# A change to a kernel

A Trainium2 kernel in raw Bass for eight cores. Each change is traced through the code before it is run; then its result is given, and at the end why.

## The inputs

From the reference program:

~~~python
kernel_name = 'mk_seq_postln_d1_jaxref_1024_54949a'
def setup_inputs(seed: int = 0):
    np.random.seed(seed)
    _w = jnp.asarray
    def _L0_attn_setup():
        import jax, jax.numpy as jnp
        import numpy as np
        DT = 1.0
        N_HEAD = 16
        key = jax.random.key(seed)
        ks = jax.random.split(key, 10)
        B, T, D = (2, 2048, 1024)
        s = 1.0 / np.sqrt(D)
        return {'x': jax.random.normal(ks[0], (B, T, D), dtype=jnp.float32), 'Wq': jax.random.uniform(ks[1], (D, D), jnp.float32, -s, s), 'bq': jnp.zeros((D,), jnp.float32), 'Wk': jax.random.uniform(ks[2], (D, D), jnp.float32, -s, s), 'bk': jnp.zeros((D,), jnp.float32), 'Wv': jax.random.uniform(ks[3], (D, D), jnp.float32, -s, s), 'bv': jnp.zeros((D,), jnp.float32), 'Wo': jax.random.uniform(ks[4], (D, D), jnp.float32, -s, s), 'bo': jnp.zeros((D,), jnp.float32), 'alpha': jnp.float32(0.01)}
    _L0_attn_in = _L0_attn_setup()
    def _L0_ffn_setup():
        import jax, jax.numpy as jnp
        import numpy as np
        BLOCK = 16
        _GRID = jnp.array([0.0, 0.5, 1.0, 1.5, 2.0, 3.0, 4.0, 6.0], dtype=jnp.float32)
        _MID = jnp.array([0.25, 0.75, 1.25, 1.75, 2.5, 3.5, 5.0], dtype=jnp.float32)
        def fp4_quant_dequant(x):
            shape = x.shape
            xb = x.reshape(shape[:-1] + (shape[-1] // BLOCK, BLOCK))
            scale = jnp.max(jnp.abs(xb), axis=-1, keepdims=True) / 6.0
            scale = jnp.maximum(scale, jnp.float32(1e-12))
            xn = xb / scale
            idx = jnp.searchsorted(_MID, jnp.abs(xn))
            q = _GRID[idx] * jnp.sign(xn) * scale
            return q.reshape(shape)
        def fp4_linear(x, w):
            xq = fp4_quant_dequant(x)
            wq = fp4_quant_dequant(w)
            return jnp.einsum('bsk,nk->bsn', xq, wq)
        key = jax.random.key(seed)
        k1, k2, k3, k4 = jax.random.split(key, 4)
        H, I = (1024, 2816)
        x = jax.random.normal(k1, (4, 4096, H), dtype=jnp.float32)
        w_gate = jax.random.normal(k2, (I, H), dtype=jnp.float32) * 0.02
        w_up = jax.random.normal(k3, (I, H), dtype=jnp.float32) * 0.02
        w_down = jax.random.normal(k4, (H, I), dtype=jnp.float32) * 0.02
        return {'x': x, 'w_gate': w_gate, 'w_up': w_up, 'w_down': w_down}
    _L0_ffn_in = _L0_ffn_setup()
    _d = {
        "L0_attn_x": _L0_attn_in["x"],
        "L0_attn_Wq": _L0_attn_in["Wq"],
        "L0_attn_bq": _L0_attn_in["bq"],
        "L0_attn_Wk": _L0_attn_in["Wk"],
        "L0_attn_bk": _L0_attn_in["bk"],
        "L0_attn_Wv": _L0_attn_in["Wv"],
        "L0_attn_bv": _L0_attn_in["bv"],
        "L0_attn_Wo": _L0_attn_in["Wo"],
        "L0_attn_bo": _L0_attn_in["bo"],
        "L0_attn_alpha": _L0_attn_in["alpha"],
        "L0_ffn_w_gate": _L0_ffn_in["w_gate"],
        "L0_ffn_w_up": _L0_ffn_in["w_up"],
        "L0_ffn_w_down": _L0_ffn_in["w_down"],
    }
    _x0 = _d["L0_attn_x"]
    _d["L0_attn_x"] = jax.random.normal(jax.random.fold_in(jax.random.key(seed), 1), (8, 2048, 1024), dtype=_x0.dtype)
    del _x0
    return _d
~~~

## The kernel

This version passes the check below. Parts that the changes do not touch are left out, as marked.

~~~python
import numpy as np
import concourse.bass as bass
import concourse.mybir as mybir
from concourse.bass_utils import run_bass_kernel_spmd
from contextlib import ExitStack
F32 = mybir.dt.float32
BF16 = mybir.dt.bfloat16
U16 = mybir.dt.uint16
AF = mybir.ActivationFunctionType
ALU = mybir.AluOpType
AX = mybir.AxisListType
T = 2048
D = 1024
NP = 8
NTT = T // 128
NCT = D // 128
QC = 512
NQC = T // QC
I_FF = 2816
HF = I_FF // 2
NIT = I_FF // 128
EPS = 1e-5
S_MUL = 2.0 ** 63 / 6.0
S_MIN = 1e-12 * 2.0 ** 63
X_MUL = (1.0 - 2.0 ** -24) * 2.0 ** -63
Q_MUL = 2.0 ** 63
class Sem:
    def __init__(self, nc, es, name):
        self.h = es.enter_context(nc.semaphore(name))
        self.n = 0
class Tok:
    def __init__(self, sem, at, seq):
        self.sem = sem
        self.at = at
        self.seq = seq
        self.val = None
class Prog:
    ENGS = ("tensor", "vector", "scalar", "gpsimd", "sync")
    def __init__(self):
        self.ops = {e: [] for e in self.ENGS}
        self.own = {}
        self.seq = 0
    def op(self, eng, at, fn, waits=(), sem=None, k=1, signal=True):
        self.seq += 1
        if sem is None and signal:
            sem = self.own[eng]
        tok = Tok(sem, at, self.seq) if sem is not None else None
        waits = [t for t in waits if t is not None]
        for t in waits:
            assert (t.at, t.seq) < (at, self.seq), (eng, t.at, at)
        self.ops[eng].append((at, self.seq, fn, waits, sem, k, tok))
        return tok
    def finish(self):
        for eng in self.ENGS:
            self.ops[eng].sort(key=lambda o: (o[0], o[1]))
            for (_, _, _, _, sem, k, tok) in self.ops[eng]:
                if sem is not None:
                    sem.n += k
                    tok.val = sem.n
    def emit(self, eng, e):
        done = {}
        for (_, _, fn, waits, sem, k, _) in self.ops[eng]:
# ... lines 63 to 73 left out
def build_program():
    nc = bass.Bass("TRN2", target_bir_lowering=False)
    dram = lambda n, s, dt=F32, kind="ExternalInput": nc.dram_tensor(n, s, dt, kind=kind).ap()
# ... lines 77 to 101 left out
    with es:
        for e, n in (("tensor", "sT"), ("vector", "sV"), ("scalar", "sA"), ("gpsimd", "sG")):
            p.own[e] = Sem(nc, es, n)
        sem = lambda n: Sem(nc, es, n)
        sems = lambda n, k: [Sem(nc, es, f"{n}{i}") for i in range(k)]
        BASE = 16384
        KB = 1024
        def sb(name, cols, dt, off):
            size = cols * (4 if dt == F32 else 2)
            assert off % 32 == 0 and BASE + off + size <= 229344, (name, off, size)
            return nc.alloc_sbuf_tensor_at(name, [128, cols], dt, offset=BASE + off).ap()
        O_C = 0
        O_X = 17 * KB
        O_AT = O_X + 32 * KB
        O_R1 = O_AT + 32 * KB
        O_R2 = O_R1 + 44 * KB
        O_EV = O_R2 + 48 * KB
        O_QZ = O_EV + 10 * KB
# ... lines 120 to 123 left out
        nhalf = sb("nhalf", 1, F32, O_C + 128)
# ... lines 125 to 134 left out
        VW = NTT * 4 * 144
        Vt = [sb("V0", VW, BF16, O_R1 + 16 * KB), sb("V1", VW, BF16, O_R2)]
        VV = [v.rearrange("p (k n d) -> p k n d", n=4, d=144) for v in Vt]
        KT = [sb("KT0", T, BF16, O_R1 + 34 * KB), sb("KT1", T, BF16, O_R2 + 18 * KB)]
        QR = [[sb(f"Q{i}{n}", QC, BF16, o + n * KB) for n in range(4)]
              for i, o in enumerate((O_R2 + 22 * KB, O_R2 + 26 * KB, O_R1 + 38 * KB))]
        PTR = 5
        PT = [sb(f"PT{i}", 2 * QC, BF16, O_R2 + (30 + 2 * i) * KB) for i in range(PTR)]
        SD = [sb(f"SD{i}", 2 * QC, F32, O_R2 + (40 + 4 * i) * KB) for i in range(2)]
# ... lines 144 to 146 left out
        cD = sb("cD", 8, F32, O_C + 192)
        cR = sb("cR", 8, F32, O_C + 224)
# ... lines 149 to 153 left out
        ring = [sb(f"ring{i}", D, F32, O_X + 4 * KB * i) for i in range(4)]
        wo = sb("wos", NCT * D, BF16, O_X + 16 * KB).rearrange("p (c d) -> p c d", d=D)
        wdT = sb("wdT", NIT * D, BF16, O_X + 20 * KB).rearrange(
            "p (q i d) -> p q i d", i=NIT, d=128)
# ... lines 158 to 160 left out
        O_Z = O_R1 + 88 * KB
# ... lines 162 to 165 left out
        hqT = [sb(f"hqT{i}", I_FF, BF16, O_Z + 26624 + 5632 * i).rearrange(
            "p (i t) -> p i t", t=128) for i in range(2)]
        wrow = [sb(f"wrow{i}", D, F32, O_QZ + 4 * KB * i) for i in range(5)] + ring
        W_SLOT = [5, 6, 7, 8] + [(0, 1, 2, 3, 4, 5)[k % 6] for k in range(NTT - 4)]
        assert O_QZ == O_Z + 14 * KB
        stat2 = sb("stat2", 64, F32, O_C + 3 * KB)
# ... lines 172 to 176 left out
        ps = es.enter_context(nc.psum_tensor("ps", [128, 4096], F32)).ap()
# ... lines 178 to 182 left out
        TE, DV, AC, PO, SP = "tensor", "vector", "scalar", "gpsimd", "sync"
        op = p.op
        def quant_chain(src, xn, o, F, r, s):
            nb = F // 16
            blk = lambda a: a.rearrange("p (b k) -> p b k", k=16)
            bc = lambda a: a.unsqueeze(2).broadcast_to([128, nb, 16])
            r, s = r[:, 0:nb], s[:, 0:nb]
            hi = xn.bitcast(U16)[:, 1::2]
            u = o.bitcast(U16)
            k = F / 1024.0
            return [
                (1.22 * k, lambda e: e.tensor_reduce(
                    out=r, in_=blk(src), axis=AX.X, op=ALU.max, apply_absolute_value=True)),
                (0.22, lambda e: e.tensor_scalar(
                    out=s, in0=r, scalar1=S_MUL, scalar2=S_MIN, op0=ALU.mult, op1=ALU.max)),
                (0.56 * k, lambda e: e.reciprocal(out=r, in_=s)),
                (1.23 * k, lambda e: e.scalar_tensor_tensor(
                    out=blk(xn), in0=blk(src), scalar=X_MUL, in1=bc(r),
                    op0=ALU.mult, op1=ALU.mult)),
                (0.69 * k, lambda e: e.tensor_scalar(
                    out=u, in0=hi, scalar1=32.0, scalar2=None, op0=ALU.add)),
                (0.43 * k, lambda e: e.tensor_scalar(
                    out=u, in0=u, scalar1=0xFFC0, scalar2=None, op0=ALU.bitwise_and)),
                (1.23 * k, lambda e: e.scalar_tensor_tensor(
                    out=blk(o), in0=blk(o), scalar=Q_MUL, in1=bc(s),
                    op0=ALU.mult, op1=ALU.mult)),
            ]
# ... lines 210 to 213 left out
        def load_x(c, a):
            t_x[c] = op(PO, a, lambda e: e.dma_start(
                out=xT[:, c], in_=xT_h[c].rearrange("p (c t) -> p c t", t=QC)),
                sem=d_x[c], k=16)
        def load_qk(hp, a, free):
            s = hp % 2
            for w, h in ((0, wq_h), (1, wk_h)):
                t_w[hp] = op(PO, a, lambda e, w=w, h=h: e.dma_start(
                    out=wqk[s][w], in_=h[hp].rearrange("p (c m) -> p c m", m=128)),
                    [free], sem=d_w[s], k=16)
        def load_v(g, a, free):
            t_v[g] = op(PO, a, lambda e: e.dma_start(
                out=wvs, in_=wv_h[g].rearrange("p (c m) -> p c m", m=512)),
                [free], sem=d_v, k=16)
# ... lines 228 to 266 left out
        t2 = op(DV, -95.5, lambda e: e.scalar_tensor_tensor(
            out=tab, in0=tab, scalar=-1.0, in1=tab, op0=ALU.mult, op1=ALU.max), [t_i])
        t3 = op(AC, -95, lambda e: e.activation(
            out=tab, in_=tab, func=AF.Exp, scale=aneg[:, 0:1]), [t1, t2])
# ... lines 271 to 288 left out
        NU = len(units)
        def at(u, j):
            return 16 * u + j
# ... lines 292 to 297 left out
        BUF = [(j - (j > 7)) % 2 for j in range(16)]
        durs = []
        def dv(a, dur, fn, waits):
            durs.append((a, dur))
            return op(DV, a, fn, waits)
        first_jobs = []
        for c in range(NQC):
# ... lines 305 to 328 left out
        PB, DB = 4, 5
# ... lines 330 to 339 left out
        def put_proj(job, keys, bi=PB):
# ... lines 341 to 398 left out
            if kind == "V" and g == 0 and tt == NTT - 1:
                load_v(1, ke + 0.1, tok)
        def score(u, kt, half, n, q0, q1, out, a, need, signal):
            hp, r0 = units[u][0], 64 * half
            return op(TE, a, lambda e: e.matmul(
                out=out, lhsT=KT[hp % 2][r0:r0 + 64, kt * 128:(kt + 1) * 128],
                rhs=QR[u % 3][n][r0:r0 + 64, q0:q1], start=True, stop=True,
                tile_position=(r0, 0)), need, signal=signal)
        def put_score(u, j, nominal):
# ... lines 408 to 431 left out
            if st[0] == "N":
                order = (1, 0) if j % 4 == 0 else (0, 1)
                for half in order:
                    tk = score(u, st[1], half, n, 0, 512, pt[:, half * 512:half * 512 + 512],
                               k0, need if half == order[0] else [], half == order[1])
            else:
                q0 = 256 if j == 3 else 0
                for i, k in enumerate(st[1:]):
                    for half in range(2):
                        c0 = 512 * half + 256 * i
                        tk = score(u, k, half, n, q0, q0 + 256, pt[:, c0:c0 + 256], k0,
                                   need if i + half == 0 else [], i + half == 2)
            s_tok[(u, j)] = (tk, k0)
            free_at[buf] = 1e9
            if j % 4 == 1:
                n = b // 2
                old = sd_exp[n]
                km = max(k0 + 0.3, old.at + 0.02 if old is not None else -1e9)
                x0 = 128 * (1 - b % 2)
                f = dv(km, 0.69, lambda e: e.tensor_tensor(
                    out=SD[n][:, 512 * (b % 2):512 * (b % 2) + 512].rearrange(
                        "p (h q) -> p h q", h=2),
                    in0=dt.rearrange("p (h q) -> p h q", h=2),
                    in1=toep[:, x0:x0 + 256].unsqueeze(1).broadcast_to([128, 2, 256]),
                    op=ALU.mult), [tok, t_tab, old, t_bo if u == 0 else None])
                bfree[DB] = ([f], km)
                s_tok[(u, 8 * n + 7)] = (f, km)
            slot_last[hp] = tk
            q_last[u] = tk
# ... lines 461 to 465 left out
        ex_last = [-50.0]
        av_at = [-50.0]
        def put_exp(u, j):
            hp, qc = units[u]
            st = steps[u][j]
            exp_put.add((u, j))
            tok, a0 = s_tok[(u, j)]
            k0 = max(ex_last[0] + 0.02, at(u, j) + 1.0, a0 + 0.05)
            ri = pt_n[0] % PTR
            pt_n[0] += 1
            if pt_free[ri] is not None:
                k0 = max(k0, pt_free[ri].at + 0.02)
            ex_last[0] = k0
            need = [tok, pt_free[ri], t_tab]
            if st[0] == "D":
                f = op(AC, k0, lambda e: e.activation(
                    out=PT[ri], in_=SD[j // 8], func=AF.Exp), need)
                sd_exp[j // 8] = f
            else:
                src = sc_ps[BUF[j]]
                if st[0] == "N":
                    m = 4 * qc - st[1] - 1 if st[1] < 4 * qc else st[1] - 4 * qc - 4
                    scl = (sclB if st[1] < 4 * qc else sclA)[:, m:m + 1]
                    f = op(AC, k0, lambda e: e.activation(
                        out=PT[ri], in_=src, func=AF.Exp, scale=scl), need)
                else:
                    for i in range(2):
                        m = 1 - i if j == 3 else i
                        scl = (sclB if j == 3 else sclA)[:, m:m + 1]
                        part = lambda t, i=i: t.rearrange("p (h q) -> p h q", h=2)[
                            :, :, 256 * i:256 * i + 256]
                        f = op(AC, k0, lambda e, scl=scl, part=part: e.activation(
                            out=part(PT[ri]), in_=part(src), func=AF.Exp, scale=scl),
                            need if i == 0 else [], signal=i == 1)
                free_tok[BUF[j]], free_at[BUF[j]] = [f], k0
            g = hp // 4
            first, last = j == 0, j == 15
            need = [f] + [v_tok[(g, k)] for k in st[1:]] + [t_one if u == 0 and first else None]
            ka = max([k0 + (1.5 if first else 0.5), av_at[0] + 0.02]
                     + [t.at + 0.02 for t in need if t is not None])
            if first and u > 0:
                need = need + evac[u - 1]
                ka = max([ka] + [t.at + 0.02 for t in evac[u - 1]])
            if st[0] == "N":
                prods = [(h, st[1], 512 * h, 0, 512) for h in range(2)]
            else:
                q0 = 256 if j in (3, 15) else 0
                prods = [(h, k, 512 * h + 256 * i if st[0] == "F" else 256 * h + 512 * i, q0, 256)
                         for i, k in enumerate(st[1:]) for h in range(2)]
            for i, (h, k, c0, q0, w) in enumerate(prods):
                tok = op(TE, ka, lambda e, h=h, k=k, c0=c0, q0=q0, w=w: e.matmul(
                    out=ps_ab[h][:, q0:q0 + w], lhsT=VV[g][:, k, hp % 4, 8 * h:8 * h + 128],
                    rhs=PT[ri][:, c0:c0 + w], start=first, stop=j > 12,
                    skip_group_check=True), need if i == 0 else [], signal=i == len(prods) - 1)
            av_at[0] = ka
            pt_free[ri] = tok
            av_last[hp] = tok
            if last:
                put_norm(u, ka, tok)
        d_n1 = sem("dN1")
        d_n2 = sem("dN2")
        d_n3 = sem("dN3")
        d_n4 = sem("dN4")
        recip = [None]
        def put_norm(u, ka, av):
            hp, qc = units[u]
            s = u % 2
            ev = []
            for half in range(2):
                ev.append(dv(ka + 0.1 + 0.01 * half, 0.68, lambda e, half=half: e.tensor_copy(
                    out=AVs[s][half], in_=ps_ab[half]), [av, norm.get(u - 2)]))
            evac[u] = ev
            for half, row in enumerate((64, 56)):
                t1 = op(PO, ka + 0.5, lambda e, half=half, row=row: e.dma_start(
                    out=den_d[s:s + 1, half * QC:(half + 1) * QC],
                    in_=AVs[s][half][row:row + 1, :]), ev, sem=d_n1, k=16)
            t2 = op(PO, ka + 0.6, lambda e: e.dma_start(
                out=cD, in_=den_d[s].rearrange("(p j) -> p j", j=8)), [t1, recip[0]],
                sem=d_n2, k=16)
            t3 = dv(ka + 5.5, 0.15, lambda e: e.reciprocal(out=cR, in_=cD), [t2, rec_st[0]])
            recip[0] = t3
            t4 = op(PO, ka + 5.6, lambda e: e.dma_start(
                out=rec_d[s].rearrange("(p j) -> p j", j=8), in_=cR), [t3], sem=d_n3, k=16)
            rec_st[0] = t4
            for half in range(2):
                t5 = op(PO, ka + 5.7, lambda e, half=half: e.dma_start(
                    out=recD[64 * half:64 * half + 64, :],
                    in_=rec_d[s:s + 1, half * QC:(half + 1) * QC].broadcast_to([64, QC])),
                    [t4, norm.get(u - 1)], sem=d_n4, k=16)
            km = ka + 14.0 if u < NU - 1 else ka + 14.0 + 9.0
            for half in range(2):
                lo = slice(64 * half, 64 * half + 64)
                norm[u] = dv(km + 0.1 * half, 0.68, lambda e, half=half, lo=lo: e.tensor_tensor(
                    out=attnT[lo, hp, qc * QC:(qc + 1) * QC], in0=AVs[s][half][lo, :],
                    in1=recD[lo, :], op=ALU.mult), [t5])
        rec_st = [None]
        for i, job in enumerate(first_jobs):
            put_proj(job, [-48.0 + 2.0 * i] * 8, bi=(4, 5, 0, 1, 2, 3)[i % 6])
        for i in range(2):
            free_tok[i] = bfree[2 * i][0] + bfree[2 * i + 1][0]
            free_at[i] = max(bfree[2 * i][1], bfree[2 * i + 1][1])
        exps = [(u, j) for u in range(NU) for j in range(16)]
        xi = 0
        def drain(cond):
            nonlocal xi
            while cond():
                put_exp(*exps[xi])
                xi += 1
        seq = []
        for u in range(NU):
            for j in range(16):
                if steps[u][j][0] != "D":
                    seq.append((at(u, j) - 0.98, "S", u, j))
            n = len(jobs[u])
            for i, job in enumerate(jobs[u]):
                b_ = at(u, 4 * (i * 4 // n) + 0.6)
                seq.append((b_, "P", job, [b_ + x for x in (0, 0, 0, 1, 1, 1, 2, 2)]))
        seq.sort(key=lambda t: t[0])
        for nominal, kind, a_, b_ in seq:
            if kind == "P":
                put_proj(a_, b_)
            else:
                drain(lambda: free_at[BUF[b_]] > 1e8
                      or a_ > 0 and b_ % 4 == 0 and (a_ - 1, 8 * (b_ // 8) + 7) not in exp_put)
                put_score(a_, b_, nominal)
        drain(lambda: xi < len(exps))
        A_END = ex_last[0] + 4.0
        t_attn = [norm[u] for u in range(NU - 4, NU)]
        wg_r = wg_h.rearrange("(n q) c -> n q c", q=128)
        wu_r = wu_h.rearrange("(n q) c -> n q c", q=128)
        wd_r = wd_h.rearrange("(n q) i -> n q i", q=128)
        chunks = []
        for n in range(NIT):
            chunks.append((wg_r[n], wgs_d[n], D))
            chunks.append((wu_r[n], wus_d[n], D))
        for n in range(8):
            for h in range(2):
                chunks.append((wd_r[n, :, h * HF:(h + 1) * HF],
                               wds_d[n, :, h * HF:(h + 1) * HF], HF))
        d_wl = sems("dWL", 2)
        d_wt = sems("dWT", 2)
        d_ws = sems("dWS", 2)
        U_US, P_US = 1.27, 0.95
        t_of = lambda a: a * U_US if a > 0 else a * P_US
        k_of = lambda t: t / U_US if t > 0 else t / P_US
        durs.sort()
        def fill_gaps(slack):
            t, i, out, ka = t_of(-18.0), 0, [], -18.0
            while i < len(durs) and durs[i][0] <= ka:
                i += 1
            for _, _, F in chunks:
                for d, _ in quant_chain(wst[0][:, 0:F], wst[0][:, 0:F], wqo[0][:, 0:F], F, qr, qs):
                    while i < len(durs) and t + d > t_of(durs[i][0]) + slack:
                        t = max(t, t_of(durs[i][0])) + durs[i][1]
                        ka = durs[i][0]
                        i += 1
                    nk = durs[i][0] if i < len(durs) else 1e9
                    ka = max(ka + 1e-5, min(k_of(t), nk - 0.005))
                    out.append((ka, k_of(t)))
                    t += d
            return out, k_of(t)
        for slack in (0.2, 0.4, 0.6, 0.8, 1.0, 1.5, 2.0, 3.0, 5.0, 8.0):
            places, q_end = fill_gaps(slack)
# ... lines 629 to 634 left out
        def w_load(k, a):
            src, _, F = chunks[k]
            loads[k] = op(SP, a, lambda e: e.dma_start(out=wst[k % 2][:, 0:F], in_=src),
                          [w_read.get(k - 2), t_x[3] if k < 2 else None],
                          sem=d_wl[k % 2], k=16)
        w_load(0, -40.0)
        w_load(1, -39.9)
        prev = None
        for k, (src, dst, F) in enumerate(chunks):
            s = k % 2
            x = wst[s][:, 0:F]
            o = wqo[s][:, 0:F]
            for n, (dur, fn) in enumerate(quant_chain(x, x, o, F, qr, qs)):
                need = [prev]
                if n == 0:
                    need.append(loads[k])
                if n == 4:
                    need.append(w_tr.get(k - 2))
                prev = op(DV, nxt[0], fn, need)
                nxt = next(places, (nxt[0] + 1e-5, q_end))
                cur = nxt[0]
                if n == 4:
                    w_read[k] = prev
                    if k + 2 < len(chunks):
                        w_load(k + 2, cur)
            t3 = wtr[s][:, 0:F].rearrange("p (c i) -> p c i", i=128)
            w_tr[k] = op(SP, cur + 0.1, lambda e, t3=t3, o=o: e.dma_start_transpose(
                out=t3, in_=o), [prev, w_st.get(k - 2)], sem=d_wt[s], k=16)
            w_st[k] = op(SP, cur + 5.0, lambda e, dst=dst, s=s, F=F: e.dma_start(
                out=dst, in_=wtr[s][:, 0:F]), [w_tr[k]], sem=d_ws[s], k=16)
        W_DONE = cur + 5.0
        t_ws = [w_st[len(chunks) - 2], w_st[len(chunks) - 1]]
        t_wgu = [w_st[2 * NIT - 2], w_st[2 * NIT - 1]]
        assert W_DONE < A_END, (W_DONE, A_END, slack)
        X0 = A_END + 10.0
        SLOT = 0.222
        gate = t_attn + [prev] + t_ws + [av_last[NP - 1]]
        pe_gate = list(free_tok[0]) + list(free_tok[1])
        started = set()
        def fop(eng, a, fn, waits=(), sem=None, k=1, signal=True):
            waits = list(waits)
            if eng not in started:
                started.add(eng)
                waits += gate if eng == SP else pe_gate
            return op(eng, a, fn, waits, sem=sem, k=k, signal=signal)
        d_wo = sem("dWO")
        t_pj = proj_last["all"]
        t_wo = op(PO, at(30, 9), lambda e: e.dma_start(
            out=wo, in_=wo_h.rearrange("p (c d) -> p c d", d=D)), [t_pj], sem=d_wo, k=16)
        SEG = [(0, 4), (4, 4), (8, 3), (11, 4), (15, 4), (19, 3)]
        d_wg = sems("dWG", 6)
        d_wu = sems("dWU", 6)
        t_wg, t_wu = {}, {}
        wgs_r = wgs_d.rearrange("n p x -> p n x")
        wus_r = wus_d.rearrange("n p x -> p n x")
        flat = lambda a: a.rearrange("p n c i -> p n (c i)")
        for c, (n0, nn) in enumerate(SEG):
            a, was = ((at(30, 1), [t_pj]), (at(24, 5), [v_tok[(1, NTT - 1)]]),
                      (at(25, 5), [av_last[3]]), (at(26, 5), [av_last[3]]),
                      (at(28, 9), [av_last[3], slot_last[6]]),
                      (at(30, 5), [slot_last[6], q_last[29]]))[c]
            t_wg[c] = op(SP, a, lambda e, n0=n0, nn=nn: e.dma_start(
                out=flat(wgT[:, n0:n0 + nn]), in_=wgs_r[:, n0:n0 + nn, :]),
                was + t_wgu, sem=d_wg[c], k=16)
        d_rl = sems("dRL", 4)
        d_rs = sems("dRS", 4)
        d_wl2 = sems("dYL", 9)
        d_ws2 = sems("dYS", 9)
        d_xt = sems("dXT", 2)
        d_ht = [sems("dHTa", 2), sems("dHTb", 2)]
        d_wdl = sems("dWDL", 2)
        x_r = x_h.rearrange("(t p) d -> t p d", p=128)
        x1_r = x1_d.rearrange("(t p) d -> t p d", p=128)
        out_r = out_h.rearrange("(t p) d -> t p d", p=128)
        dve = [X0]
        queue = []
        fchain = [prev]
        class Chain:
            def __init__(self, ready, ops, done):
                self.ready = ready
                self.ops = ops
                self.toks = []
                self.done = done
                self.end = None
            def step(self):
                dur, fn, extra = self.ops[len(self.toks)]
                a = max(dve[0], self.ready)
                tk = fop(DV, a, fn, [self.toks[-1] if self.toks else fchain[0]] + extra())
                fchain[0] = tk
                self.toks.append(tk)
                dve[0] = a + dur
                if len(self.toks) == len(self.ops):
                    self.end = dve[0]
                    queue.remove(self)
                    self.done(tk, dve[0])
        def fill(until):
            while queue:
                c = queue[0]
                a = max(dve[0], c.ready)
                if a + c.ops[len(c.toks)][0] * 0.5 > until:
                    return
                c.step()
        def urgent(t, dur, fn, waits):
            fill(t)
            a = max([t, dve[0]] + [w.at + 0.001 for w in waits if w is not None])
            tk = fop(DV, a, fn, waits)
            dve[0] = a + dur
            return tk, a + dur
        def force(c, n):
            while len(c.toks) < n:
                queue[0].step()
        junk_tok = [None]
        ln_n = [0]
        def layer_norm(x, t, tk):
            st = 8 * (ln_n[0] % 8)
            ln_n[0] += 1
            c = lambda i: stat[:, st + i:st + i + 1]
            a1 = fop(AC, t, lambda e: e.activation(
                out=junk, in_=x, func=AF.Identity, accum_out=c(0)), [tk, junk_tok[0]])
            a2 = fop(AC, t + 0.01, lambda e: e.activation(
                out=junk, in_=x, func=AF.Square, accum_out=c(1)), [a1])
            junk_tok[0] = a2
            t += 2.2
            ts = lambda o, i, m, b_: (lambda e: e.tensor_scalar(
                out=c(o), in0=c(i), scalar1=m, scalar2=b_, op0=ALU.mult, op1=ALU.add))
            tt = lambda o, i, j, f: (lambda e: e.tensor_tensor(
                out=c(o), in0=c(i), in1=j, op=f))
            g1 = fop(PO, t, ts(2, 0, -1.0 / D, 0.0), [a2])
            g2 = fop(PO, t, ts(3, 1, 1.0 / D, EPS), [g1])
            g3 = fop(PO, t, tt(4, 2, c(2), ALU.mult), [g2])
            g4 = fop(PO, t, tt(5, 3, c(4), ALU.subtract), [g3])
            g5 = fop(PO, t, tt(6, 5, nhalf, ALU.pow), [g4])
            g6 = fop(PO, t, tt(7, 2, c(6), ALU.mult), [g5])
            n = fop(AC, t + 2.4, lambda e: e.activation(
                out=x, in_=x, func=AF.Identity, scale=c(6), bias=c(7)), [g6])
            return n, t + 3.7
        ln_w = [0]
        ln_done = [None] * 4
# ... lines 773 to 793 left out
        y_free = [(None, 0.0), (None, 0.0)]
        y_n = [0]
        pe = [X0]
        w_free = {i: None for i in range(9)}
        x1_st = {}
        w_last = [None]
        def job_w(tt):
            s = W_SLOT[tt]
            row = wrow[s]
            if tt < 4:
                a = at(30, 1)
                ld = op(SP, a, lambda e: e.dma_start(out=row, in_=x_r[tt]),
                        [t_pj], sem=d_wl2[s], k=16)
            else:
                a = max(X0 - 8.0, pe[0] - 12.0,
                        w_free[s].at + 0.01 if w_free[s] else 0.0)
                ld = op(SP, a, lambda e: e.dma_start(out=row, in_=x_r[tt]),
                        [w_free[s]] if w_free[s] else [prev] + t_ws, sem=d_wl2[s], k=16)
            y = y_n[0] % 2
            y_n[0] += 1
            t0 = max(pe[0], y_free[y][1] + 0.01, a + 0.1)
            ya = ps_y[y]
            need = [t_wo, y_free[y][0], norm[NU - 4 + tt // 4], t_bo]
            for c in range(2):
                fop(TE, t0, lambda e, c=c: e.matmul(
                    out=ya[:, c * 512:(c + 1) * 512], lhsT=one33[0:33, :],
                    rhs=bo33[0:33, c * 512:(c + 1) * 512], start=True, stop=False),
                    need if c == 0 else [], signal=False)
            for i in range(NCT):
                for c in range(2):
                    last = i == NCT - 1 and c == 1
                    tk = fop(TE, t0, lambda e, i=i, c=c: e.matmul(
                        out=ya[:, c * 512:(c + 1) * 512],
                        lhsT=attnT[:, i, tt * 128:(tt + 1) * 128],
                        rhs=wo[:, i, c * 512:(c + 1) * 512],
                        start=False, stop=(i == NCT - 1)), [], signal=last)
            pe[0] = t0 + 18 * SLOT
            w_last[0] = tk
            rt, t = urgent(pe[0] + 0.05, 1.25, lambda e: e.tensor_tensor(
                out=row, in0=ya, in1=row, op=ALU.add), [tk, ld])
            y_free[y] = (rt, t)
            nt, t = layer_norm_w(row, rt)
            sv = fop(PO, t + 0.1, lambda e: e.dma_start(out=x1_r[tt], in_=row),
                     [nt], sem=d_ws2[s], k=16)
            x1_st[tt] = (sv, t + 3.5)
            w_free[s] = sv
        ring_n = [0]
        ring_user = [None, None, None]
        def take_ring():
            s = ring_n[0] % 3
            ring_n[0] += 1
            old = ring_user[s]
            if old is None:
                return s, w_free[6 + s]
            if isinstance(old, Chain):
                force(old, 5)
                return s, old.toks[4]
            return s, old
        x1_chain = {}
        x1q_tr = {}
        xt_last = {}
        xt_at = {}
        def start_x1(tt, t):
            s, fr_ = take_ring()
            row = ring[1 + s]
            sv, ts = x1_st[tt]
            a = max(t, ts - 2.0, fr_.at + 0.01, sv.at + 0.01)
            ld = fop(SP, a, lambda e: e.dma_start(out=row, in_=x1_r[tt]),
                     [fr_, sv], sem=d_rl[s], k=16)
            q = tt % 2
            if tt >= 2:
                force(x1_chain[tt - 2], 7)
            def done_(tok, t_):
                b_ = max([t_ + 0.05] + ([xt_last[tt - 2].at + 0.01] if tt >= 2 else []))
                x1q_tr[tt] = fop(SP, b_, lambda e: e.dma_start_transpose(
                    out=x1qT[q], in_=x1q[q]), [tok, xt_last.get(tt - 2)],
                    sem=d_xt[q], k=16)
                xt_at[tt] = b_ + 6.0
            ch = quant_chain(row, row, x1q[q], D, fr, fs)
            ex = [lambda: [ld], lambda: [], lambda: [], lambda: [],
                  lambda: [x1q_tr.get(tt - 2)], lambda: [], lambda: []]
            c = Chain(max(a, ts) + 5.0, [(d, f, x) for (d, f), x in zip(ch, ex)], done_)
            queue.append(c)
            x1_chain[tt] = c
            ring_user[s] = c
        g_n = [0]
        h_n = [0]
        h_chain = [None, None, None]
        silu_tok, mul_tok = {}, {}
        hq_tr = {}
        hq_at = {}
        hcs = {}
        d_last = {}
        def segment(tt, ci, xt):
            n0, nn = SEG[ci]
            n_ = g_n[0]
            g_n[0] += 1
            g = n_ % 2
            F = nn * 128
            half = ci // 3
            c0 = (n0 - 11 * half) * 128
            if ci % 3 == 0:
                h_n[0] += 1
                if h_chain[(h_n[0] - 1) % 3] is not None:
                    force(h_chain[(h_n[0] - 1) % 3], 5)
            hs = (h_n[0] - 1) % 3
            t0 = pe[0]
            for k_, (wT, pst, tw) in enumerate(((wgT, ps_g, t_wg), (wuT, ps_u, t_wu))):
                for i in range(NCT):
                    need = []
                    if i == 0:
                        need = [xt, tw[ci], silu_tok.get(n_ - 2) if k_ == 0
                                else mul_tok.get(n_ - 2)]
                        t0 = max([t0] + [w.at + 0.001 for w in need if w is not None])
                    last = i == NCT - 1
                    tk = fop(TE, t0, lambda e, i=i, wT=wT, pst=pst: e.matmul(
                        out=pst[g][:, 0:F], lhsT=x1qT[tt % 2][:, i, :],
                        rhs=wT[:, n0:n0 + nn, i, :], start=(i == 0),
                        stop=(i == NCT - 1)), need, signal=last)
                if k_ == 0:
                    tg = tk
                t0 += 8 * SLOT * F / 512
            pe[0] = t0
            mo = mul_tok.get(n_ - 2)
            si = fop(AC, max(t0 - 8 * SLOT * F / 512 + 0.05, mo.at + 0.01 if mo else 0),
                     lambda e: e.activation(
                out=sg[g][:, 0:F], in_=ps_g[g][:, 0:F], func=AF.Silu), [tg, mo])
            silu_tok[n_] = si
            ch_ = h_chain[hs]
            old = [ch_.toks[4]] if ch_ is not None else gate + list(w_free.values())
            mu, t = urgent(t0 + 0.05, 0.68 * F / 512, lambda e: e.tensor_tensor(
                out=hb[hs][:, c0:c0 + F], in0=sg[g][:, 0:F], in1=ps_u[g][:, 0:F],
                op=ALU.mult), [tk, si] + old)
            mul_tok[n_] = mu
            if ci % 3 == 2:
                idx = 2 * tt + half
                q = idx % 2
                def done_(tok, t_):
                    fr_ = d_last.get(tt - 2)
                    b_ = max(t_ + 0.05, fr_.at + 0.01 if fr_ else 0.0)
                    hq_tr[idx] = fop(SP, b_, lambda e: e.dma_start_transpose(
                        out=hqT[tt % 2][:, 11 * half:11 * half + 11, :], in_=hq[q]),
                        [tok, fr_], sem=d_ht[half][tt % 2], k=16)
                    hq_at[idx] = b_ + 8.0
                cc = quant_chain(hb[hs], hb[hs], hq[q], HF, fr, fs)
                ex = [lambda: [mu], lambda: [], lambda: [], lambda: [],
                      lambda: [hq_tr.get(idx - 2)], lambda: [], lambda: []]
                c = Chain(t, [(d, f, x) for (d, f), x in zip(cc, ex)], done_)
                queue.append(c)
                h_chain[hs] = c
                hcs[idx] = c
            return tk
        def job_g(tt):
            force(x1_chain[tt], 7)
            if tt >= 2:
                force(hcs[2 * tt - 3], 7)
            pe[0] = max(pe[0], xt_at[tt])
            for ci in range(6):
                tk = segment(tt, ci, x1q_tr[tt])
            xt_last[tt] = tk
        t_wd = []
        out_last = {}
        def job_d(tt):
            force(hcs[2 * tt + 1], 7)
            pe[0] = max(pe[0], hq_at[2 * tt + 1])
            s, fr_ = take_ring()
            row = ring[1 + s]
            a = max(pe[0] - 6.0, fr_.at + 0.01)
            ld = fop(SP, a, lambda e: e.dma_start(out=row, in_=x1_r[tt]),
                     [fr_, x1_st[tt][0]], sem=d_rl[s], k=16)
            y = y_n[0] % 2
            y_n[0] += 1
            ya = ps_y[y]
            t0 = max(pe[0], y_free[y][1] + 0.01, a + 0.1)
            for it in range(NIT):
                for c in range(2):
                    last = it == NIT - 1 and c == 1
                    tk = fop(TE, t0, lambda e, it=it, c=c: e.matmul(
                        out=ya[:, c * 512:(c + 1) * 512], lhsT=hqT[tt % 2][:, it, :],
                        rhs=wdT[:, 4 * c:4 * c + 4, it, :],
                        start=(it == 0), stop=(it == NIT - 1)),
                        [hq_tr[2 * tt], hq_tr[2 * tt + 1], y_free[y][0]] + t_wd
                        if it == 0 and c == 0 else [], signal=last)
            pe[0] = t0 + 44 * SLOT
            d_last[tt] = tk
            rt, t = urgent(pe[0] + 0.05, 1.25, lambda e: e.tensor_tensor(
                out=row, in0=ya, in1=row, op=ALU.add), [tk, ld])
            y_free[y] = (rt, t)
            nt, t = layer_norm(row, t + 0.05, rt)
            sv = fop(PO, t + 0.1, lambda e: e.dma_start(out=out_r[tt], in_=row),
                     [nt], sem=d_rs[s], k=16)
            ring_user[s] = sv
            out_last[s] = sv
        for tt in range(NTT):
            job_w(tt)
            if tt >= 9 and tt % 2 or tt == 14:
                c = (9, 11, 13, 14, 15).index(tt)
                for c in ((c,), (c, c + 1))[tt == 15]:
                    n0, nn = SEG[c]
                    t_wu[c] = fop(SP, pe[0] - 2.0 + 0.1 * c, lambda e, n0=n0, nn=nn: e.dma_start(
                        out=flat(wuT[:, n0:n0 + nn]), in_=wus_r[:, n0:n0 + nn, :]),
                        gate, sem=d_wu[c], k=16)
            if tt == 4:
                start_x1(0, pe[0])
            if tt == 6:
                start_x1(1, pe[0])
        wd_s = wds_d.rearrange("q p x -> p q x")
        for h in range(2):
            t_wd.append(fop(SP, pe[0] + 0.2, lambda e, h=h: e.dma_start(
                out=wdT[:, 4 * h:4 * h + 4].rearrange("p q i d -> p q (i d)"),
                in_=wd_s[:, 4 * h:4 * h + 4, :]), [w_last[0]], sem=d_wdl[h], k=16))
        LAG = 1
        for tt in range(NTT + LAG):
            if tt < NTT:
                job_g(tt)
                if tt + 2 < NTT:
                    start_x1(tt + 2, pe[0] - 10.0)
            if tt >= LAG:
                job_d(tt - LAG)
        END = pe[0] + 100.0
        for r in sorted(out_last):
            op(SP, END, lambda e, r=r: e.wait_ge(d_rs[r].h, d_rs[r].n), [], signal=False)
        p.finish()
        with nc.Block() as block:
            @block.tensor
            def _(e):
                p.emit("tensor", e)
            @block.vector
            def _(e):
                p.emit("vector", e)
            @block.scalar
            def _(e):
                p.emit("scalar", e)
            @block.gpsimd
            def _(e):
                p.emit("gpsimd", e)
            @block.sync
            def _(e):
                p.emit("sync", e)
    return nc
def kernel(L0_attn_x, L0_attn_Wq, L0_attn_bq, L0_attn_Wk, L0_attn_bk,
           L0_attn_Wv, L0_attn_bv, L0_attn_Wo, L0_attn_bo, L0_attn_alpha,
# ... lines 1036 to 1038 left out
    B = x.shape[0]
    def pairs(w):
        return f32(np.asarray(w).T.reshape(NCT, 128, NP, 128).transpose(2, 1, 0, 3)
                   .reshape(NP, 128, NCT * 128))
    ins = {
# ... lines 1044 to 1050 left out
        "bv_b": f32(np.tile(np.asarray(L0_attn_bv).reshape(1, D), (128, 1))),
        "bo_b": f32(np.asarray(L0_attn_bo).reshape(1, D)),
        "alpha_b": f32(np.tile(np.asarray(L0_attn_alpha).reshape(1, 1), (128, 1))),
# ... lines 1054 to 1056 left out
    in_maps = [dict(ins, x=f32(x[b]),
                    xT=f32(x[b].T.reshape(NCT, 128, NQC, QC).transpose(2, 1, 0, 3)
                           .reshape(NQC, 128, NCT * QC))) for b in range(B)]
    res = run_bass_kernel_spmd(nc, in_maps, core_ids=list(range(B)))
    out = np.stack([res.results[b]["out"] for b in range(B)], axis=0)
    return out.astype(np.float32)
~~~

## The check

Each version is built for the chip and then run in the instruction-level simulator with its race detector on. The run must end, and the outputs must be finite and agree with the reference within bounds. A version can fail by a data race, a semaphore race, a deadlock, NaN or inf, wrong values, a read of memory that it has not written, or a refusal by the build. The simulator fills memory that was never written with NaN and refuses most reads of bytes that still belong to an earlier tile.

## Change 1, to the kernel above

~~~diff
--- before.py
+++ after.py
@@ -501,7 +501,7 @@
             g = hp // 4
             first, last = j == 0, j == 15
             need = [f] + [v_tok[(g, k)] for k in st[1:]] + [t_one if u == 0 and first else None]
-            ka = max([k0 + (1.5 if first else 0.5), av_at[0] + 0.02]
+            ka = max([k0 + (2.6 if first else 0.5), av_at[0] + 0.02]
                      + [t.at + 0.02 for t in need if t is not None])
             if first and u > 0:
                 need = need + evac[u - 1]
@@ -542,17 +542,18 @@
             t2 = op(PO, ka + 0.6, lambda e: e.dma_start(
                 out=cD, in_=den_d[s].rearrange("(p j) -> p j", j=8)), [t1, recip[0]],
                 sem=d_n2, k=16)
-            t3 = dv(ka + 5.5, 0.15, lambda e: e.reciprocal(out=cR, in_=cD), [t2, rec_st[0]])
+            kr = ka + 8.0 if u < NU - 1 else ka + 19.0
+            t3 = dv(kr, 0.15, lambda e: e.reciprocal(out=cR, in_=cD), [t2, rec_st[0]])
             recip[0] = t3
-            t4 = op(PO, ka + 5.6, lambda e: e.dma_start(
+            t4 = op(PO, kr + 0.1, lambda e: e.dma_start(
                 out=rec_d[s].rearrange("(p j) -> p j", j=8), in_=cR), [t3], sem=d_n3, k=16)
             rec_st[0] = t4
             for half in range(2):
-                t5 = op(PO, ka + 5.7, lambda e, half=half: e.dma_start(
+                t5 = op(PO, kr + 0.2, lambda e, half=half: e.dma_start(
                     out=recD[64 * half:64 * half + 64, :],
                     in_=rec_d[s:s + 1, half * QC:(half + 1) * QC].broadcast_to([64, QC])),
                     [t4, norm.get(u - 1)], sem=d_n4, k=16)
-            km = ka + 14.0 if u < NU - 1 else ka + 14.0 + 9.0
+            km = ka + 18.0 if u < NU - 1 else ka + 33.0
             for half in range(2):
                 lo = slice(64 * half, 64 * half + 64)
                 norm[u] = dv(km + 0.1 * half, 0.68, lambda e, half=half, lo=lo: e.tensor_tensor(
@@ -701,6 +702,7 @@
         d_wl2 = sems("dYL", 9)
         d_ws2 = sems("dYS", 9)
         d_xt = sems("dXT", 2)
+        d_fin = sems("dFin", 2)
         d_ht = [sems("dHTa", 2), sems("dHTb", 2)]
         d_wdl = sems("dWDL", 2)
         x_r = x_h.rearrange("(t p) d -> t p d", p=128)
@@ -876,6 +878,9 @@
             queue.append(c)
             x1_chain[tt] = c
             ring_user[s] = c
+        HB_WAS = ((), (0,), (0, 1))
+        HQ_WAS = ((1, 2), (2,))
+        HQT_WAS = ((3, 4), (4,))
         g_n = [0]
         h_n = [0]
         h_chain = [None, None, None]
@@ -920,7 +925,7 @@
                 out=sg[g][:, 0:F], in_=ps_g[g][:, 0:F], func=AF.Silu), [tg, mo])
             silu_tok[n_] = si
             ch_ = h_chain[hs]
-            old = [ch_.toks[4]] if ch_ is not None else gate + list(w_free.values())
+            old = [ch_.toks[4]] if ch_ is not None else gate + [w_free[i] for i in HB_WAS[hs]]
             mu, t = urgent(t0 + 0.05, 0.68 * F / 512, lambda e: e.tensor_tensor(
                 out=hb[hs][:, c0:c0 + F], in0=sg[g][:, 0:F], in1=ps_u[g][:, 0:F],
                 op=ALU.mult), [tk, si] + old)
@@ -931,13 +936,16 @@
                 def done_(tok, t_):
                     fr_ = d_last.get(tt - 2)
                     b_ = max(t_ + 0.05, fr_.at + 0.01 if fr_ else 0.0)
+                    was = [w_free[i] for i in HQT_WAS[tt % 2]] if tt < 2 else []
                     hq_tr[idx] = fop(SP, b_, lambda e: e.dma_start_transpose(
                         out=hqT[tt % 2][:, 11 * half:11 * half + 11, :], in_=hq[q]),
-                        [tok, fr_], sem=d_ht[half][tt % 2], k=16)
+                        [tok, fr_] + was, sem=d_ht[half][tt % 2], k=16)
                     hq_at[idx] = b_ + 8.0
                 cc = quant_chain(hb[hs], hb[hs], hq[q], HF, fr, fs)
                 ex = [lambda: [mu], lambda: [], lambda: [], lambda: [],
-                      lambda: [hq_tr.get(idx - 2)], lambda: [], lambda: []]
+                      lambda: [hq_tr.get(idx - 2)] + (
+                          [w_free[i] for i in HQ_WAS[q]] if idx < 2 else []),
+                      lambda: [], lambda: []]
                 c = Chain(t, [(d, f, x) for (d, f), x in zip(cc, ex)], done_)
                 queue.append(c)
                 h_chain[hs] = c
@@ -965,17 +973,29 @@
             y_n[0] += 1
             ya = ps_y[y]
             t0 = max(pe[0], y_free[y][1] + 0.01, a + 0.1)
-            for it in range(NIT):
-                for c in range(2):
-                    last = it == NIT - 1 and c == 1
-                    tk = fop(TE, t0, lambda e, it=it, c=c: e.matmul(
-                        out=ya[:, c * 512:(c + 1) * 512], lhsT=hqT[tt % 2][:, it, :],
-                        rhs=wdT[:, 4 * c:4 * c + 4, it, :],
-                        start=(it == 0), stop=(it == NIT - 1)),
-                        [hq_tr[2 * tt], hq_tr[2 * tt + 1], y_free[y][0]] + t_wd
-                        if it == 0 and c == 0 else [], signal=last)
+            final = tt == NTT - 1
+            order = [(it, c) for it in range(NIT) for c in range(2)]
+            if final:
+                order = [(it, c) for c in range(2) for it in range(NIT)]
+            tks = []
+            for it, c in order:
+                need = []
+                if (it, c) == (0, 0):
+                    need = [hq_tr[2 * tt], y_free[y][0]] + t_wd
+                elif (it, c) == (NIT // 2, 0):
+                    need = [hq_tr[2 * tt + 1]]
+                last = it == NIT - 1 and (c == 1 or final)
+                tk = fop(TE, t0, lambda e, it=it, c=c: e.matmul(
+                    out=ya[:, c * 512:(c + 1) * 512], lhsT=hqT[tt % 2][:, it, :],
+                    rhs=wdT[:, 4 * c:4 * c + 4, it, :],
+                    start=(it == 0), stop=(it == NIT - 1)), need, signal=last)
+                if last:
+                    tks.append(tk)
             pe[0] = t0 + 44 * SLOT
             d_last[tt] = tk
+            if final:
+                last_rows(row, ya, tks, ld, t0)
+                return
             rt, t = urgent(pe[0] + 0.05, 1.25, lambda e: e.tensor_tensor(
                 out=row, in0=ya, in1=row, op=ALU.add), [tk, ld])
             y_free[y] = (rt, t)
@@ -984,6 +1004,34 @@
                      [nt], sem=d_rs[s], k=16)
             ring_user[s] = sv
             out_last[s] = sv
+        def last_rows(row, ya, tks, ld, t0):
+            hv = lambda a, h: a[:, 512 * h:512 * h + 512]
+            c = lambda i, j=1: stat2[:, i:i + j]
+            st = []
+            for h in range(2):
+                rt, t = urgent(t0 + 22 * SLOT * (h + 1), 0.63, lambda e, h=h: e.tensor_tensor(
+                    out=hv(row, h), in0=hv(ya, h), in1=hv(row, h), op=ALU.add), [tks[h], ld])
+                tk, t = urgent(t, 0.75, lambda e, h=h: e.bn_stats(
+                    out=c(6 * h, 6), in_=hv(row, h)), [rt])
+                st.append(tk)
+            tk, t = urgent(t, 0.21, lambda e: e.bn_aggr(out=c(12, 2), in_=c(0, 12)), st)
+            tk, t = urgent(t, 0.15, lambda e: e.tensor_scalar(
+                out=c(0), in0=c(12), scalar1=-1.0, scalar2=None, op0=ALU.mult), [tk])
+            tk, t = urgent(t, 0.15, lambda e: e.tensor_scalar(
+                out=c(1), in0=c(13), scalar1=EPS, scalar2=None, op0=ALU.add), [tk])
+            tk = fop(PO, t + 0.05, lambda e: e.tensor_tensor(
+                out=c(14), in0=c(1), in1=nhalf, op=ALU.pow), [tk])
+            tk = fop(PO, t + 0.06, lambda e: e.tensor_tensor(
+                out=c(15), in0=c(0), in1=c(14), op=ALU.mult), [tk])
+            t += 1.0
+            n0 = fop(AC, t + 0.05, lambda e: e.activation(
+                out=hv(row, 0), in_=hv(row, 0), func=AF.Identity, scale=c(14), bias=c(15)), [tk])
+            n1, _ = urgent(t + 0.05, 0.6, lambda e: e.tensor_scalar(
+                out=hv(row, 1), in0=hv(row, 1), scalar1=c(14), scalar2=c(15),
+                op0=ALU.mult, op1=ALU.add), [tk])
+            for h, n in enumerate((n0, n1)):
+                fop((PO, SP)[h], t + 1.0, lambda e, h=h: e.dma_start(
+                    out=hv(out_r[NTT - 1], h), in_=hv(row, h)), [n], sem=d_fin[h], k=16)
         for tt in range(NTT):
             job_w(tt)
             if tt >= 9 and tt % 2 or tt == 14:
@@ -1013,6 +1061,8 @@
         END = pe[0] + 100.0
         for r in sorted(out_last):
             op(SP, END, lambda e, r=r: e.wait_ge(d_rs[r].h, d_rs[r].n), [], signal=False)
+        for f in d_fin:
+            op(SP, END, lambda e, f=f: e.wait_ge(f.h, f.n), [], signal=False)
         p.finish()
         with nc.Block() as block:
             @block.tensor
~~~

### Trace

1. The hunks, in order.
 - `put_exp`: the first AV matmul key goes from `k0 + 1.5` to `k0 + 2.6`.
 - `put_norm`: `kr` places the reciprocal, the `rec_d` store and the `recD` broadcast. `km` becomes `ka + 18.0`, or `ka + 33.0` for the last unit.
 - `d_fin`: two new semaphores.
 - `HB_WAS`, `HQ_WAS`, `HQT_WAS`: the waits on all of `w_free` are split over `hb`, `hq`, `hqT`.
 - `job_d`: the second-half transpose wait moves to `it == 11`; the last row tile runs column half by column half.
 - `last_rows`: new tail using `stat2`, `ps_y` halves, `row` halves and two stores.
 - The end waits on `d_fin`.

2. First AV key. Keys only sort each queue, and `op` asserts every waited token has a smaller (at, seq). Thus every wait points backwards in one global order, and no cycle of queue order and waits can form. At j=0, ka = k0+2.6; j=1 and j=2 follow at +0.02 steps; j=3 is back at k0+0.5. The `PT` ring has five slots, so exp j=5 reuses the slot of j=0, and `k0 = max(k0, pt_free[ri].at + 0.02)` keeps the key later. `evac[u-1]` is still waited for.

3. `put_norm` in the middle. Units lie about 16 keys apart. With ka'=0 and ka=16: t2 at 16.6 waits for the old t3 at 8.0; t3 at 24.0 waits for the old t4 at 8.1; t5 at 24.2 waits for `norm[u-1]` at 18.1; evac of u+1 at 32.1 waits for `norm[u-1]` at 18.1. All keys rise. `cD` is guarded by `recip[0]`, `cR` by `rec_st[0]`, `recD` by `norm.get(u - 1)`. `rec_d[s]` is rewritten for u+2 only after t3(u+2) on the vector queue, which follows `norm[u]`, and that waited for t5(u). The shared counters keep one unit's pair of increments behind the previous unit's waits.

4. The last unit. t3 is at ka+19, t5 at ka+19.2 and norm at ka+33.0 and ka+33.1. With e = `ex_last`, ka = e+0.5, so `norm[NU-1].at` = e+33.6. Does any consumer have a smaller key and trip the assertion?
 X0 = e+14. `job_w(12)` is the first to read the last query chunk, at e+14+12·3.996, about e+62. The first `fop(SP, ...)` carries `gate`, with `t_attn` in it: it is `start_x1(0, pe[0])` after `job_w(4)`, where pe[0] is at least e+14+5·3.996 = e+33.98. The earlier `job_w` loads use `op`, not `fop`. So 33.6 < 33.98: tight, but it holds. The final drain spaces exps by `at(u, j) + 1.0`, so ka gains no backlog.

5. `durs` shifts, and `fill_gaps` sees it. Does `assert W_DONE < A_END` still hold? The last unit's two late operations move beyond A_END, the rest move within a unit, and total vector work is the same. The slack loop tries up to 8.0. Lines 629 to 634 are left out; nothing printed makes the end later by much.

6. The alias waits. `O_QZ == O_Z + 14 * KB`, so `wrow0..4` begin at O_Z+14336, 18432, 22528, 26624 and 30720, each 4096 bytes.
 `hqT[0]` is 26624 to 32256, touching rows 3 and 4. `hqT[1]` is 32256 to 37888, touching row 4. This equals `HQT_WAS`.
 The offsets of `hb` and `hq` are in left-out lines. Their sizes are 5632 and 2816 bytes. Packed just below 26624, `hq` is 20992 and 23808, and `hb` is 4096, 9728 and 15360. Then `hq0` touches rows 1 and 2, `hq1` row 2, `hb0` none, `hb1` row 0, and `hb2` rows 0 and 1. That reproduces both tables exactly. The placement is inferred, not printed.

7. Are the waits attached to the first writer? `hb[hs]` is written by the three multiplies of a half; `h_chain[hs]` is set only at `ci % 3 == 2`, so all three carry `HB_WAS[hs]` on first use. `hq[q]` is first written by chain step 4, the u16 add, where the extra wait sits for idx 0 and 1. `hqT` is written by both transposes of tt 0 and 1, each with `was`. The row stores are complete when `w_free[i]` is met, since its count is the full 16 increment.
 `w_free` is final by then, as all `job_w` calls precede `job_g`. `Chain.step` does not raise its key over its waits: rows 1 and 2 were last stored by tt 11 and 12, and row 4 by tt 14, whose store key is a few units past its matmuls. The first transpose comes after `job_w(15)` plus three segments (about 11 units) and a chain, so the assertions hold. Row 5 (`ring[0]`) has no later writer, so dropping its wait loses nothing.

8. Moved wait in `job_d`. Matmuls with it 0 to 10 read `hqT[:, 0:11]`, from transpose 2tt; it 11 on reads the second half. In the normal order (11,0) precedes every other it ≥ 11. In the final order (11,0) lies in the c=0 run, before all of c=1. The tensor queue keeps matmuls in program order.

9. Final order and PSUM. Each c owns 512 fp32 columns, one 2 KiB bank, if `ps_y` is bank aligned as the existing matmuls need. The PSUM page of the Trainium skill says `first_mm` clears bits only in its own bank, and that different banks may be accessed together. So the c=0 add may run under the c=1 matmuls. `tks` gets one token per half, each on the last matmul of that half, and matmuls complete in issue order.

10. `last_rows`, operand by operand. The add has one PSUM input and one SBUF input, legal for VectorE, and waits for `tks[h]` and `ld`. `bn_stats` takes 512 fp32 and writes 6 columns; `bn_aggr` reads 12 after both stats tokens and writes columns 12 and 13. Column 0 is overwritten after `bn_aggr`, under its token, and column 1 follows in the chain. GpSimd reads `c(1)` after the second tensor_scalar, `nhalf` as `layer_norm` already does, then `c(0)` and `c(14)` with its own wait between. The result is var+eps to the power −0.5 and −mean·rstd: the right scale and bias.
 The two normalising instructions write disjoint halves, each after the last GpSimd token. Do old `stat2` readers race? The unseen `layer_norm_w` may use it, but its result precedes the store in `x1_st[tt]`; every such store is waited for by a load that a vector chain later waited for. That orders them.

11. Stores and end. Each store waits for its own half's token; keys t+1.05 and t+0.05 for the writers... the activation and the vector write both sit at t+0.05 after `t += 1.0`, and the stores at t+1.0. Each `d_fin` gets one 16 increment, and SP waits on both at END, 100 units later. `ring_user` and `y_free` are not updated on return, but no job follows. The chain queue is empty, so `fill` does nothing.

12. Weighing. No fault found. The riskiest new access is the first write of `hb`, `hq` and `hqT` over the `wrow` bytes, closed by `[w_free[i] for i in HB_WAS[hs]]` and its two companions, with the offsets partly inferred. The closest assertion is the SP gate with 0.38 of margin. The forecast is a pass.

Verdict before the run: it passes the check (chance of passing: 84 in 100).

### Result

The version passed the check. It also gave the right result on a Trainium2 chip.

## Why change 1 passed

A near version failed with a data race:

~~~text
RaceCondition: Single-core race (core 0)
WRITE(hqT0_113) without proper synchronization with prior op READ(wrow4_119) that updates dYS4 to 32, but this WRITE only waited on dYS4 >= 16. Both are SDMA packets (numbered per (queue, engine) ring, over the whole run, in the order their producers registered them): prior is packets on SWDGE queue 0 (qPoolDynamic) engines 0,1,2,3,4,5,6,7,8,9,10,11,12,13,14,15 (#229 on engine 0); current is packets on HWDGE queue of SP (qSPDynamicHW) engines 0,1,2,3,4,5,6,7,8,9,10,11,12,13,14,15 (#223 on engine 0): different DMA queues, and nothing but a waited semaphore orders packets across queues. Remedy:  [cut]
[cut]
~~~

From that version to this one:

~~~diff
--- before.py
+++ after.py
@@ -881,5 +881,5 @@
         HB_WAS = ((), (0,), (0, 1))
         HQ_WAS = ((1, 2), (2,))
-        HQT_WAS = ((2, 3), (3, 4))
+        HQT_WAS = ((3, 4), (4,))
         g_n = [0]
         h_n = [0]
~~~

The riskiest part is dropping `list(w_free.values())` from `old`; `gate` stays. In the passing kernel the first multiply into each `hb` waited there for every `wrow` store. The quant chain and the transpose into `hqT` followed that multiply, so they inherited the order. The change splits this wait by buffer, so the last store of every row that a buffer overlaps must be ordered before that buffer's first write; naming the row in its table does this.

From the printed offsets, `hqT[0]` covers O_Z+26624 to 32256. `wrow3` begins at 26624 and `wrow4` covers 30720 to 34816, so `hqT[0]` overlaps rows 3 and 4. `hqT[1]`, 32256 to 37888, overlaps row 4 only. `HQT_WAS = ((3, 4), (4,))` says exactly that, and `[tok, fr_] + was` puts it on the transposes of tt 0 and 1.

The near version had `((2, 3), (3, 4))`, with row 4 missing for `hqT[0]`. By `W_SLOT`, row 4 serves tt 8 and tt 14, so its second store raises dYS4 to 32. The message names that pair: the write of `hqT0_113` against the read of `wrow4_119`, with only dYS4 >= 16 waited on. The deciding rule is in the message: "nothing but a waited semaphore orders packets across queues". The DMA page of the Trainium skill agrees.

The trace in hindsight. The forecast was right. Step 6 decided it with the row overlaps, and step 7 with where the waits sit. Steps 5, 7 and 12 have false words. Step 5, "two late operations move beyond A_END": there are three, one reciprocal and two products, and they were already beyond it. With ka = e+0.5, the old reciprocal at ka+5.5 is e+6.0 against A_END at e+4. Step 7, "about 11 units": three segments take 3.552 + 3.552 + 2.664 = 9.768; the order still holds. Step 12, "The closest assertion is the SP gate": taken over all waits this is not so, since in `put_norm` t5 at kr+0.2 waits for t4 at kr+0.1, though that spacing is built in. The `hb` and `hq` offsets in step 6, the slack search in step 5 and the `stat2` use by `layer_norm_w` in step 10 rest on left-out lines. The pass settles that the assertions hold and no race was reported; the chip gave the right result.

To carry over. When one wait on all old users of a region is split into waits per buffer, compute each new buffer's byte range against every old slot, and check that the wait for each overlapped slot's last DMA, at its full semaphore count, reaches the first writer.
